# Running-max pass of the attention: causal-chunk mask moved from TensorE to VectorE, units regrouped into two key spans, TensorE hold matmuls removed

A Trainium2 kernel in raw Bass, reviewed for correctness before it was run.

## The reference

~~~python
import numpy as np
import jax
import jax.numpy as jnp
def _softmax(x, axis=-1):
    return jax.nn.softmax(x, axis=axis)
def _gelu(x):
    return jax.nn.gelu(x, approximate=True)
def _silu(x):
    return jax.nn.silu(x)
def _sigmoid(x):
    return jax.nn.sigmoid(x)
def _layernorm(x, axis=-1, eps=1e-05):
    m = jnp.mean(x, axis=axis, keepdims=True)
    v = jnp.var(x, axis=axis, keepdims=True)
    return (x - m) / jnp.sqrt(v + eps)
def _scatter_add(tgt, idx, src, axis=0):
    return tgt.at[idx].add(src)
def _segment_sum(src, seg, n):
    return jax.ops.segment_sum(src, seg, n)
kernel_name = 'mk_seq_postln_d1_jaxref_r8_e9314e'
def setup_inputs(seed: int=0):
    np.random.seed(seed)
    _w = jnp.asarray
    def _L0_attn_setup():
        import jax, jax.numpy as jnp
        import numpy as np
        CHUNK = 64
        HEADS = 16
        def _chunk_mask(T, cs):
            idx = jnp.arange(T)
            blk = idx // cs * cs
            qb = blk[:, None]
            kb = blk[None, :]
            masked = (qb >= kb) & (idx[None, :] - idx[:, None] - 2 * (kb - qb) >= 1)
            return masked
        key = jax.random.key(seed)
        ks = jax.random.split(key, 6)
        B, T, C = (2, 256, 128)
        w = 0.02
        return {'x': jax.random.normal(ks[0], (B, T, C), jnp.float32), 'Wq': jax.random.normal(ks[1], (C, C), jnp.float32) * w, 'bq': jnp.zeros((C,), jnp.float32), 'Wk': jax.random.normal(ks[2], (C, C), jnp.float32) * w, 'bk': jnp.zeros((C,), jnp.float32), 'Wv': jax.random.normal(ks[3], (C, C), jnp.float32) * w, 'bv': jnp.zeros((C,), jnp.float32), 'Wo': jax.random.normal(ks[4], (C, C), jnp.float32) * w, 'bo': jnp.zeros((C,), jnp.float32), 'attn_scale': jnp.full((1,), 1.0 / np.sqrt(C // HEADS), jnp.float32)}
    _L0_attn_in = _L0_attn_setup()
    def _L0_ffn_setup():
        import jax, jax.numpy as jnp
        import numpy as np
        H = 128
        I = 64
        E = 32
        TOP_K = 6
        N_GROUP = 8
        TOPK_GROUP = 4
        SCALE = 2.5
        N_SHARED = 2
        SI = I * N_SHARED
        B, S = (2, 128)
        key = jax.random.key(seed)
        ks = jax.random.split(key, 8)
        x = jax.random.normal(ks[0], (B, S, H), jnp.float32)
        gate_weight = jax.random.normal(ks[1], (E, H), jnp.float32) * 0.02
        e_score_correction_bias = jax.random.normal(ks[2], (E,), jnp.float32) * 0.01
        experts_gate_up = jax.random.normal(ks[3], (E, 2 * I, H), jnp.float32) * 0.02
        experts_down = jax.random.normal(ks[4], (E, H, I), jnp.float32) * 0.02
        shared_gate_w = jax.random.normal(ks[5], (SI, H), jnp.float32) * 0.02
        shared_up_w = jax.random.normal(ks[6], (SI, H), jnp.float32) * 0.02
        shared_down_w = jax.random.normal(ks[7], (H, SI), jnp.float32) * 0.02
        return {'x': x, 'gate_weight': gate_weight, 'e_score_correction_bias': e_score_correction_bias, 'experts_gate_up': experts_gate_up, 'experts_down': experts_down, 'shared_gate_w': shared_gate_w, 'shared_up_w': shared_up_w, 'shared_down_w': shared_down_w}
    _L0_ffn_in = _L0_ffn_setup()
    _d = {'L0_attn_x': _L0_attn_in['x'], 'L0_attn_Wq': _L0_attn_in['Wq'], 'L0_attn_bq': _L0_attn_in['bq'], 'L0_attn_Wk': _L0_attn_in['Wk'], 'L0_attn_bk': _L0_attn_in['bk'], 'L0_attn_Wv': _L0_attn_in['Wv'], 'L0_attn_bv': _L0_attn_in['bv'], 'L0_attn_Wo': _L0_attn_in['Wo'], 'L0_attn_bo': _L0_attn_in['bo'], 'L0_attn_attn_scale': _L0_attn_in['attn_scale'], 'L0_ffn_gate_weight': _L0_ffn_in['gate_weight'], 'L0_ffn_e_score_correction_bias': _L0_ffn_in['e_score_correction_bias'], 'L0_ffn_experts_gate_up': _L0_ffn_in['experts_gate_up'], 'L0_ffn_experts_down': _L0_ffn_in['experts_down'], 'L0_ffn_shared_gate_w': _L0_ffn_in['shared_gate_w'], 'L0_ffn_shared_up_w': _L0_ffn_in['shared_up_w'], 'L0_ffn_shared_down_w': _L0_ffn_in['shared_down_w']}
    _x0 = _d['L0_attn_x']
    _d['L0_attn_x'] = jax.random.normal(jax.random.fold_in(jax.random.key(seed), 1), (2, 1024, 128), dtype=_x0.dtype)
    del _x0
    return _d
def reference(L0_attn_x, L0_attn_Wq, L0_attn_bq, L0_attn_Wk, L0_attn_bk, L0_attn_Wv, L0_attn_bv, L0_attn_Wo, L0_attn_bo, L0_attn_attn_scale, L0_ffn_gate_weight, L0_ffn_e_score_correction_bias, L0_ffn_experts_gate_up, L0_ffn_experts_down, L0_ffn_shared_gate_w, L0_ffn_shared_up_w, L0_ffn_shared_down_w):
    def _L0_attn_ref(x, Wq, bq, Wk, bk, Wv, bv, Wo, bo, attn_scale):
        import jax, jax.numpy as jnp
        import numpy as np
        CHUNK = 64
        HEADS = 16
        def _chunk_mask(T, cs):
            idx = jnp.arange(T)
            blk = idx // cs * cs
            qb = blk[:, None]
            kb = blk[None, :]
            masked = (qb >= kb) & (idx[None, :] - idx[:, None] - 2 * (kb - qb) >= 1)
            return masked
        B, T, C = x.shape
        H = HEADS
        D = C // H
        q = (x @ Wq.T + bq).reshape(B, T, H, D)
        k = (x @ Wk.T + bk).reshape(B, T, H, D)
        v = (x @ Wv.T + bv).reshape(B, T, H, D)
        scores = jnp.einsum('bqhd,bkhd->bhqk', q, k) * attn_scale[0]
        mask = _chunk_mask(T, CHUNK)
        scores = jnp.where(mask[None, None], -jnp.inf, scores)
        attn = jax.nn.softmax(scores, axis=-1)
        out = jnp.einsum('bhqk,bkhd->bqhd', attn, v).reshape(B, T, C)
        return out @ Wo.T + bo
    def _L0_ffn_ref(x, gate_weight, e_score_correction_bias, experts_gate_up, experts_down, shared_gate_w, shared_up_w, shared_down_w):
        import jax, jax.numpy as jnp
        import numpy as np
        H = 128
        I = 64
        E = 32
        TOP_K = 6
        N_GROUP = 8
        TOPK_GROUP = 4
        SCALE = 2.5
        N_SHARED = 2
        SI = I * N_SHARED
        B, S = (2, 128)
        b, s, h = x.shape
        xf = x.reshape(-1, h)
        T = xf.shape[0]
        logits = xf.astype(jnp.float32) @ gate_weight.astype(jnp.float32).T
        scores = jax.nn.sigmoid(logits)
        sfc = scores + e_score_correction_bias[None, :]
        gs = E // N_GROUP
        group_scores = sfc.reshape(T, N_GROUP, gs).max(axis=-1)
        _, gidx = jax.lax.top_k(group_scores, TOPK_GROUP)
        gmask = jnp.zeros((T, N_GROUP), bool).at[jnp.arange(T)[:, None], gidx].set(True)
        smask = jnp.repeat(gmask, gs, axis=1)
        masked = jnp.where(smask, sfc, 0.0)
        _, topk_idx = jax.lax.top_k(masked, TOP_K)
        tw = jnp.take_along_axis(scores, topk_idx, axis=1)
        tw = tw / (tw.sum(-1, keepdims=True) + 1e-20)
        tw = (tw * SCALE).astype(xf.dtype)
        combine = jnp.zeros((T, E), xf.dtype).at[jnp.arange(T)[:, None], topk_idx].add(tw)
        def expert_step(acc, inp):
            gu, dn, c = inp
            g = xf @ gu[:I].T
            u = xf @ gu[I:].T
            o = jax.nn.silu(g) * u @ dn.T
            return (acc + c[:, None] * o, None)
        routed, _ = jax.lax.scan(expert_step, jnp.zeros_like(xf), (experts_gate_up, experts_down, combine.T))
        sh = jax.nn.silu(xf @ shared_gate_w.T) * (xf @ shared_up_w.T)
        shared_out = sh @ shared_down_w.T
        return (routed + shared_out).reshape(b, s, h)
    x = L0_attn_x
    x = _layernorm(x + _L0_attn_ref(x, L0_attn_Wq, L0_attn_bq, L0_attn_Wk, L0_attn_bk, L0_attn_Wv, L0_attn_bv, L0_attn_Wo, L0_attn_bo, L0_attn_attn_scale), axis=-1)
    x = _layernorm(x + _L0_ffn_ref(x, L0_ffn_gate_weight, L0_ffn_e_score_correction_bias, L0_ffn_experts_gate_up, L0_ffn_experts_down, L0_ffn_shared_gate_w, L0_ffn_shared_up_w, L0_ffn_shared_down_w), axis=-1)
    return x
_drawn_inputs = setup_inputs
def setup_inputs(seed=0):
    import zlib
    import numpy as np
    out = dict(_drawn_inputs(seed))
    spreads = {'L0_attn_bq': (0.0, 0.8),
     'L0_attn_bk': (0.0, 0.8),
     'L0_attn_bv': (0.0, 0.384),
     'L0_attn_bo': (0.0, 0.1)}
    factors = {'L0_attn_Wq': 8.0,
     'L0_attn_Wk': 8.0,
     'L0_attn_Wv': 8.0,
     'L0_ffn_gate_weight': 8.0,
     'L0_ffn_e_score_correction_bias': 8.0,
     'L0_ffn_experts_gate_up': 8.0,
     'L0_ffn_experts_down': 8.0,
     'L0_ffn_shared_gate_w': 8.0,
     'L0_ffn_shared_up_w': 8.0,
     'L0_ffn_shared_down_w': 8.0}
    for name, (base, spread) in spreads.items():
        noise = np.random.default_rng([zlib.crc32(name.encode()), seed]).standard_normal(out[name].shape)
        drawn = base * np.exp(spread * noise) if base else spread * noise
        out[name] = jnp.asarray(drawn.astype(out[name].dtype))
    for name, factor in factors.items():
        out[name] = (out[name] * factor).astype(out[name].dtype)
    return out
~~~

## The kernel before

This version passed the check below.

Parts that the change does not touch are left out, as marked.

~~~python
import concourse.bass as bass
from concourse import mybir
from concourse.alu_op_type import AluOpType as ALU
from contextlib import ExitStack
P = 128
B, T, C = 2, 1024, 128
HEADS, D = 16, 8
CHUNK = 64
E, I, TOP_K = 32, 64, 6
N_GROUP, TOPK_GROUP = 8, 4
ROUTE_SCALE = 2.5
EPS = 1e-5
BANK = 512
NTOK = B * T
NT = NTOK // P
NC = NTOK // BANK
KT = T // P
HG = 4
GPB = HEADS // HG
NG = B * GPB
STRIP = P // HG
NS = 4
RAW = 4
NPAIR = E // 2
WIDE_G = N_GROUP + 8 - TOPK_GROUP
WIDE_E = E + 8 - TOP_K
NU = NPAIR + 1
ROWS = 48
K_EXP = ROWS + 3
ROW_HALF = P // 2
PAIRS = HG // 2
ONES = float.fromhex("0x1.007f000000000p+0")
def max_units(qts):
    units = []
    for qt in qts:
        k0, n = P * qt, T - P * qt
        for part, most in ((0, P), (1, BANK), (2, BANK)):
            m = min(n, most)
            if m:
                units += [(js, qt, k0, m, part) for js in ([(0, 1), (2, 3)] if 2 * m <= BANK else [(0,), (2,), (1,), (3,)])]
            k0, n = k0 + m, n - m
    return units
BLOCKS = [(0, 7), (0, 3), (0, 6), (0, 2), (0, 5), (0, 1), (0, 4), (0, 0), (1, 7), (1, 6), (1, 5), (1, 4)]
QH = T // BANK
HALF = KT // QH
SLOTS = 4
def width(b):
    qh, kt = BLOCKS[b]
    return min(BANK, P * (kt + 1) - BANK * qh)
def masked(b):
    qh, kt = BLOCKS[b]
    return kt // HALF == qh
def exp_units():
    units = []
    for b in range(len(BLOCKS)):
# ... lines 56 to 58 left out
EXPU = exp_units()
NE = len(EXPU)
NB = len(BLOCKS)
SPLIT_FROM = NG - 1
LOW, HIGH = range(KT // QH - 1, -1, -1), range(KT - 1, KT // QH - 1, -1)
MAXU = [max_units([*LOW, *HIGH] if g_ >= SPLIT_FROM else [*HIGH, *LOW]) for g_ in range(NG)]
NM = len(MAXU[0])
NLOW = len(max_units(LOW))
EXPS_UP_TO = [sum(u[0] <= b for u in EXPU) for b in range(NB)]
MASKS_UP_TO = [sum(masked(c) for c in range(b + 1)) for b in range(NB)]
NMASK = MASKS_UP_TO[-1]
HALF_END = {0: 7, 1: NB - 1}
TOPS = [(g_, h_) for g_ in range(NG) for h_ in ((0, 1) if g_ >= SPLIT_FROM else (None,))]
def top_of(g, qh):
    return TOPS.index((g, qh if g >= SPLIT_FROM else None))
QUAD = 4
HOLD = 10
CHUNK_STEPS = ([("out", t) for t in range(QUAD)] + [("turn", 0), ("proj", 0), ("stat", 0), ("aggr", 0), ("norm", 0),
                                                   ("x1T", 0), ("logit", 0)]
               + [("route", t) for t in range(8)] + [("comb", 0)])
ON_BANK = ("unit", "top", "out", "turn", "proj", "x1T", "logit", "comb")
ROUTED = CHUNK_STEPS.index(("route", 0))
def max_steps():
    steps = []
    for g in range(NG):
        for n in range(NM):
            steps.append(("unit", g, n))
            if n == TOP_AFTER and g:
                steps.append(("top", len(TOPS_BEFORE[g]) - 1, 0))
# ... lines 88 to 93 left out
TOP_AFTER = 3
CHUNK_LAG = 4.5
TOPS_BEFORE = [[t for t in TOPS if t[0] < g_] for g_ in range(NG)]
MSEQ = max_steps()
MAX_AT = {step: r for r, step in enumerate(step for step in MSEQ if step[0] in ON_BANK)}
RSEQ = list(MAX_AT)
RING, RING0 = 3, 5
LOOP_FIRST = {1: ROUTED, 2: 0, 3: 0}
LOOP_BASE = {1: 0, 2: 3, 3: 18}
STEP_AT = dict(zip(CHUNK_STEPS, [0, 1, 2, 3, 5, 7, 9, 10, 12, 12, 14, *range(16, 24), 24]))
LOOP = []
# ... lines 105 to 108 left out
LOOP_BANKED = [step for _, step in LOOP if step[0] in ON_BANK]
LOOP_BANKS = (4, 5)
LAST = -3e38
FIRST_FILLS = 7
FILLS = ([("w", u) for u in range(NU - 5)] + [("x", t) for t in range(QUAD)] + [("w", u) for u in range(NU - 5, NU)])
def attention_order():
# ... lines 115 to 223 left out
    while any(i[k] < len(s) for k, s in streams.items()):
# ... lines 225 to 232 left out
        when, _, k = min(now, key=lambda c: c[1]) if now else min(ready)
        t = max(t, when)
        if k == "e":
            g, n = ev[i[k]]
            b, pairs, m = EXPU[n]
            t += len(pairs) * max(m / 2.4 + 25, 110)
            e_done[g, n] = t
            todo["act"].append(("x", g, n, t + hop, 2 * len(pairs) * m / 1.2 + 170))
        elif k == "m":
            kind, g, n = step = MSEQ[i[k]]
            if kind == "unit":
                js, _, _, m, part = MAXU[g][n]
                t += len(js) * max(m / 2.4 + 10, 105) + 120 * (part == 0)
                dve = max(dve, t + hop) + len(js) * m / 0.96 + 125
                read[step] = m_done[g, n] = dve
                if n in (NLOW - 1, NM - 1):
                    dve += 300
            elif kind == "top":
                t += 150
                todo["act"].append(("top", g, 0, t + hop, 300))
            else:
                t += {"out": 330, "turn": 330, "proj": 1000, "x1T": 330, "logit": 900, "comb": 330}.get(kind, 0)
                if kind in ("turn", "logit", "comb", "x1T"):
                    todo["act"].append((kind, g, n, t + hop, 620))
                ready_at = t + hop + (1000 if kind == "x1T" else 0)
                if kind in on_dve:
# ... lines 259 to 278 left out
CHUNK_KINDS = ("turn", "x1T", "logit", "comb")
def build(nc, a, out):
    f32, bf16, f32r = mybir.dt.float32, mybir.dt.bfloat16, mybir.dt.float32r
    ACT, AX = mybir.ActivationFunctionType, mybir.AxisListType
    ctx = ExitStack()
    with ctx:
        def sb(name, shape, dt):
            return ctx.enter_context(nc.sbuf_tensor(name, shape, dt))
        def sem(name):
            return ctx.enter_context(nc.semaphore(name))
# ... lines 289 to 291 left out
        bq, bk, bqs = (sb(n, [P, 1], f32) for n in ("bq", "bk", "bqs"))
        scale = sb("scale", [P, 1], f32)
        bob, ebias = sb("bob", [P, C], f32), sb("ebias", [P, E], f32)
        gate_w = sb("gate_w", [P, E], f32)
        gate_hi, gate_lo = sb("gate_hi", [P, E], f32r), sb("gate_lo", [P, E], f32r)
        w_raw = sb("w_raw", [P, RAW, 2 * P], f32)
        w_hi, w_lo = (sb(n, [P, NU, 2 * P], f32r) for n in ("w_hi", "w_lo"))
        w_down = sb("w_down", [P, NU, P], f32)
        x = sb("x", [P, NT, C], f32)
        Vg = sb("Vg", [P, 2, KT, HG, STRIP], f32)
        rows_q = sb("rows_q", [P, NS, PAIRS * T], bf16)
        rows_k = sb("rows_k", [P, NS, PAIRS * T], bf16)
        mx = sb("mx", [P, 2, 3, HG * KT], f32)
        mxj = sb("mxj", [P, 2, HG * KT], f32)
        tops = sb("tops", [HG * KT, P], f32)
        mh = sb("mh", [HG * KT, 3, P], bf16)
        mr = sb("mr", [HG * KT, P], f32)
        bvb = sb("bvb", [P, C], f32)
        combT = sb("combT", [E, 2, BANK], f32)
        work = sb("work", [P, 1152], f32)
        yy = sb("yy", [P, 2, QUAD, C], f32)
        comb_rows = sb("comb_rows", [P, 4, BANK], f32)
        oT = sb("oT", [P, NG, T], f32)
        rec = sb("rec", [P, 2, HEADS], f32)
        stats = sb("stats", [P, NT, 6], f32)
# ... lines 317 to 319 left out
        with ExitStack() as early:
            def first(name, shape, dt):
                return early.enter_context(nc.sbuf_tensor(name, shape, dt))
            xT, V = first("xT", [P, NTOK], f32), first("V", [P, NT, C], f32)
            wq, wk, wv = (first(n, [P, C], f32) for n in ("wq", "wk", "wv"))
            first("filler", [P, 5 * C], f32)
            probs = first("probs", [P, SLOTS, HG, BANK], f32)
        x1hi, x1lo = (sb(n, [P, NTOK], f32r) for n in ("x1hi", "x1lo"))
        att, attT = ([sb(n, [P, QUAD * C], f32)[:, :], yy[:, at, :, :].rearrange("p t c -> p (t c)")]
                     for at, n in enumerate(("att", "attT")))
        sg, hh, au, moT = (v[:, s, :].bitcast(f32).rearrange("p (b n) -> p b n", b=2)
                           for s in range(2) for v in (rows_q, rows_k))
        q32 = oT[:, 0, :].rearrange("p (s n) -> p s n", s=2)
        r32 = oT[:, 1, :].rearrange("p (s n) -> p s n", s=2)
        parts = oT[:, 2:8, :].rearrange("p a b -> p (a b)").bitcast(bf16).rearrange("p (s h n) -> p s h n", h=3,
                                                                                    n=BANK)
        at = [0]
        def piece_of(n):
            at[0] += n
            return work[:, at[0] - n:at[0]]
        sc, sfc, comb, *ex = (piece_of(QUAD * E) for _ in range(5))
        comb3 = comb.rearrange("p (t e) -> p t e", e=E)
        gs, g_rest = (piece_of(QUAD * WIDE_G).rearrange("p (t g) -> p t g", g=WIDE_G) for _ in range(2))
        msk, rest = (piece_of(QUAD * WIDE_E).rearrange("p (t e) -> p t e", e=WIDE_E) for _ in range(2))
        keep = piece_of(QUAD * N_GROUP).rearrange("p (t g) -> p t g", g=N_GROUP)
        g8, m8 = (piece_of(QUAD * 8).rearrange("p (t k) -> p t k", k=8) for _ in range(2))
        CB = 4
        ps = ctx.enter_context(nc.psum_tensor("ps", [P, 8 * BANK], f32))
        def bank(n, cols=BANK, at=0):
            return ps[:, n * BANK + at:n * BANK + at + cols]
        wq_loaded = sem("wq_loaded")
# ... lines 351 to 364 left out
        parts_ready = sem("parts_ready")
        rest_split_steps = sem("rest_split_steps")
        rest_ready = sem("rest_ready")
        q_stored = [sem("q_stored_0"), sem("q_stored_1")]
        k_stored = [sem("k_stored_0"), sem("k_stored_1")]
        v_projected = sem("v_projected")
        v_ready = sem("v_ready")
        ones_set = sem("ones_set")
        rows_loaded = [sem(f"rows_loaded_{n}") for n in range(NS)]
        max_rows_loaded = [sem(f"max_rows_loaded_{n}") for n in range(NS)]
        late_rows_loaded = [sem(f"late_rows_loaded_{n}") for n in range(NS)]
        max_set = sem("max_set")
        max_scores = sem("max_scores")
        max_read = sem("max_read")
        max_joined = sem("max_joined")
        tops_turned = sem("tops_turned")
        tops_copied = sem("tops_copied")
        max_split_steps = sem("max_split_steps")
        max_rest = sem("max_rest")
        max_split = sem("max_split")
        exp_scores = sem("exp_scores")
        exps_ready = sem("exps_ready")
        values_ready = sem("values_ready")
        values_used = sem("values_used")
        output_copied = sem("output_copied")
# ... lines 390 to 433 left out
        VALUES = 4
        PROJ = (4, 5, 6, 7, 0, 1, 2, 3)
        VPROJ = (4, 5, 6, 7)
# ... lines 437 to 440 left out
        def wait_reader(eng, step):
            kind, g, n = step
            if kind == "unit":
                eng.wait_ge(max_read, NM * g + n + 1)
            elif kind == "top":
                eng.wait_ge(tops_copied, g + 1)
# ... lines 447 to 480 left out
        ACC, BACK = 6, 7
        BACK_AT = {32: 0, 38: 1, 55: 2}
        SUM_AT = {at + 2: n for at, n in BACK_AT.items()}
        STORE_AT = {at + 9: n for at, n in SUM_AT.items() if n < NC - 2}
# ... lines 485 to 504 left out
        def _(sp):
            def load_chunk(n):
                sp.dma_start(xT[:, n * BANK:(n + 1) * BANK],
                             a["xT"][:, n * BANK:(n + 1) * BANK]).then_inc(xT_loaded[n], 16)
            load_chunk(0)
            sp.dma_start(wq[:, :], a["wqT"]).then_inc(wq_loaded, 16)
            sp.dma_start(wk[:, :], a["wkT"]).then_inc(wk_loaded, 16)
            for n in range(1, NC):
                load_chunk(n)
            sp.dma_start(wv[:, :], a["wvT"]).then_inc(attn_consts_loaded, 16)
            sp.dma_start(bvb[:, :], a["bv"].to_broadcast([P, C])).then_inc(attn_consts_loaded, 16)
            sp.dma_start(ident[:, :], a["ident"]).then_inc(attn_consts_loaded, 16)
            def store_parts(n):
# ... lines 518 to 543 left out
            def store_max(t):
                (g, qh), s = TOPS[t], TOPS[t][0] % NS
                sp.wait_ge(max_split, t + 1)
                if qh is None:
                    for f in range(2):
                        for h in range(3):
                            at = ROW_HALF * f + ROWS + h
                            sp.dma_start(rows_q[at:at + 1, s, :],
                                         mh[PAIRS * KT * f:PAIRS * KT * (f + 1), h, :]).then_inc(max_rows_loaded[s], 16)
                else:
                    for f in range(2):
                        store_half(sp, t, f)
            def load_consts():
                sp.dma_start(x[:, :, :], a["x"].rearrange("(n p) c -> p n c", p=P)).then_inc(tail_consts_loaded, 16)
                sp.dma_start(wo[:, :], a["woT"]).then_inc(tail_consts_loaded, 16)
                sp.dma_start(bob[:, :], a["bo"].to_broadcast([P, C])).then_inc(tail_consts_loaded, 16)
                sp.dma_start(gate_w[:, :], a["gateT"]).then_inc(tail_consts_loaded, 16)
                sp.dma_start(ebias[:, :], a["ebias"].to_broadcast([P, E])).then_inc(tail_consts_loaded, 16)
                sp.dma_start(w_down[:, :, :], a["unitT"][:, :, 2 * P:]).then_inc(down_loaded, 16)
            def store_output(n):
# ... lines 564 to 580 left out
            for n in range(NC):
                sp.wait_ge(comb_stored[n], 16)
                for u in range(NPAIR):
# ... lines 584 to 589 left out
                    for e in range(2):
                        sp.dma_start(comb_rows[e * I:(e + 1) * I, p % CB, :],
                                     a["weights"][2 * u + e:2 * u + e + 1, n * BANK:(n + 1) * BANK]
                                     .to_broadcast([I, BANK])).then_inc(comb_rows_loaded[p % CB], 16)
            store_output(NC - 2)
            store_output(NC - 1)
            for s in range(2):
                sp.wait_ge(out_stored[s], 16 * NC // 2)
        @block.gpsimd
        def _(pool):
            for s in range(NS):
                pool.memset(rows_k[:, s, :].bitcast(f32), ONES).then_inc(ones_set, 1)
            pool.memset(half[:, :], -0.5).then_inc(consts_set, 1)
            pool.memset(Vg[:, :, :, :, :], 0.0).then_inc(consts_set, 1)
            pool.wait_ge(consts_set, 2)
            pool.memset(Vg[:, :, :, :, D:D + 1], 1.0).then_inc(consts_set, 1)
            pool.wait_ge(consts_set, 3)
            def values(g):
                pool.wait_ge(v_ready, 2 * (g // GPB + 1))
                if g >= 2:
                    pool.wait_ge(values_used, NB * (g - 1))
                c0 = (g % GPB) * STRIP
                src = V[:, (g // GPB) * KT:(g // GPB + 1) * KT, c0:c0 + STRIP]
                bias = bvb[:, c0:c0 + STRIP].unsqueeze(1).to_broadcast([P, KT, STRIP])
                pool.tensor_tensor(Vg[:, g % 2, :, :, 0:D], src.rearrange("p k (j d) -> p k j d", d=D),
                                   bias.rearrange("p k (j d) -> p k j d", d=D), ALU.add).then_inc(values_ready, 1)
                pool.wait_ge(values_ready, g + 1)
            def mask(g, b):
# ... lines 618 to 622 left out
                pool.affine_select(out=first_chunk, in_=first_chunk, compare_op=ALU.is_ge, fill=0.0, base=0,
                                   pattern=[[0, HG], [-2 * P, 2], [1, CHUNK]], channel_multiplier=-1).then_inc(squares_masked, 1)
                k = 2 * (NMASK * g + MASKS_UP_TO[b] - 1)
                pool.wait_ge(squares_masked, k + 1)
                pool.affine_select(out=second_chunk, in_=second_chunk, compare_op=ALU.is_ge, fill=0.0, base=0,
                                   pattern=[[0, HG], [1, CHUNK]], channel_multiplier=-1).then_inc(squares_masked, 1)
                pool.wait_ge(squares_masked, k + 2)
            def split_top(t):
# ... lines 631 to 635 left out
                pool.wait_ge(max_split_steps, 3 * t + 1)
                pool.tensor_tensor(mr[r, :], tops[r, :], mh[r, 0, :], ALU.add).then_inc(max_split_steps, 1)
                pool.wait_ge(max_split_steps, 3 * t + 2)
                pool.tensor_scalar(mh[r, 1, :], mr[r, :], -1.0, None, ALU.mult).then_inc(max_split_steps, 1)
                pool.wait_ge(max_split_steps, 3 * t + 3)
                pool.tensor_tensor(mr[r, :], mr[r, :], mh[r, 1, :], ALU.add).then_inc(max_rest, 1)
                pool.wait_ge(max_rest, t + 1)
                pool.tensor_scalar(mh[r, 2, :], mr[r, :], -1.0, None, ALU.mult).then_inc(max_split, 1)
# ... lines 644 to 665 left out
            def bias_x(q):
                pool.wait_ge(tail_consts_loaded, 16 * 5)
                quad = x[:, QUAD * q:QUAD * (q + 1), :]
                pool.tensor_tensor(quad, quad, bob[:, :].unsqueeze(1).to_broadcast([P, QUAD, C]),
                                   ALU.add).then_inc(x_biased, 1)
                pool.wait_ge(x_biased, q + 1)
            for n in (6, 7):
# ... lines 673 to 689 left out
        def _(act):
            act.dma_start(bq[:, :], a["bq"]).then_inc(biases_loaded, 16)
            act.dma_start(scale[:, :], a["attn_scale"].to_broadcast([P, 1])).then_inc(biases_loaded, 16)
            act.dma_start(bk[:, :], a["bk"]).then_inc(biases_loaded, 16)
            act.dma_start(identb[:, :], a["ident_bf16"]).then_inc(masks_loaded, 16)
            act.dma_start(mask_qk[:, :], a["mask_qk"]).then_inc(masks_loaded, 16)
            act.wait_ge(biases_loaded, 48)
            act.activation(bqs[:, :], bq[:, :], ACT.Copy, scale=scale[:, 0:1]).then_inc(bq_scaled, 1)
# ... lines 698 to 705 left out
            def copy_values(n):
                act.wait_ge(v_projected, n + 1)
                act.copy(V[:, 4 * n:4 * n + 4, :],
                         bank(VPROJ[n]).rearrange("p (t c) -> p t c", c=C)).then_inc(v_ready, 1)
            for n in range(5):
                copy_projection(n)
# ... lines 712 to 721 left out
            def exponentials(g, n):
# ... lines 723 to 731 left out
                else:
                    dst = dst[:, :, pairs[0], :]
                act.activation(dst, src, ACT.Exp).then_inc(exps_ready, 1)
            def copy_output(g, h):
                act.wait_ge(values_used, NB * g + HALF_END[h] + 1)
                act.copy(oT[:, g, h * BANK:(h + 1) * BANK], bank(VALUES)).then_inc(output_copied, 1)
            def copy_tops(t):
                act.wait_ge(tops_turned, t + 1)
# ... lines 740 to 743 left out
            def tail_step(kind, n, i):
                src = step_bank((kind, n, i))
                if kind == "turn":
                    act.wait_ge(out_by_channel, n + 1)
                    act.copy(attT[n % 2], src).then_inc(attT_copied, 1)
                elif kind == "x1T":
                    act.wait_ge(x1_by_channel, n + 1)
                    act.copy(x1hi[:, n * BANK:(n + 1) * BANK], src).then_inc(x1_high, 1)
                elif kind == "logit":
                    act.wait_ge(logits_ready, n + 1)
                    if n >= 2:
                        act.wait_ge(comb_ready, n - 1)
                    act.activation(ex[n % 2], src[:, 0:QUAD * E], ACT.Exp, scale=-1.0).then_inc(logits_exped, 1)
                elif kind == "comb":
                    act.wait_ge(comb_by_expert, n + 1)
                    if n >= 2:
                        act.wait_ge(comb_stored[n - 2], 16)
                    act.copy(combT[:, n % 2, :], src[0:E, :]).then_inc(comb_copied, 1)
                    act.wait_ge(comb_copied, n + 1)
                    act.dma_start(a["weights"][:, n * BANK:(n + 1) * BANK],
                                  combT[:, n % 2, :]).then_inc(comb_stored[n], 16)
            def silu(i):
                act.wait_ge(gates_ready, i + 1)
                if i >= 2:
                    wait_read(act, i - 2)
                act.activation(sg[:, i % 2, :], bank(i % 2), ACT.Silu).then_inc(silu_ready, 1)
            for kind, g, n in act_order:
                if kind == "x":
# ... lines 772 to 781 left out
            def expert_sum(n):
                act.wait_ge(down_done, NU * (n + 1))
                if n >= 2:
                    act.wait_ge(sum_by_token, n - 1)
                act.copy(moT[:, n % 2, :], bank(ACC)).then_inc(sum_copied, 1)
            for i in range(NC * NU + 1):
                if i >= NU and i % NU == 2:
# ... lines 789 to 796 left out
        def _(dve):
            dve.memset(mx[:, :, :, :], LAST).then_inc(max_set, 1)
            for n in range(6):
                s = n % 2
                dve.wait_ge(proj_copied, 2 * n + 2)
                dve.tensor_tensor(r32[:, s, :], q32[:, s, :], parts[:, n, 0, :], ALU.subtract).then_inc(split_steps, 1)
                dve.wait_ge(split_steps, 2 * n + 1)
                dve.tensor_copy(parts[:, n, 1, :], r32[:, s, :]).then_inc(split_steps, 1)
                dve.wait_ge(split_steps, 2 * n + 2)
                dve.tensor_tensor(parts[:, n, 2, :], r32[:, s, :], parts[:, n, 1, :],
                                  ALU.subtract).then_inc(parts_ready, 1)
            dve.wait_ge(max_set, 1)
            def max_unit(g, n):
                js, qt, _, m, part = MAXU[g][n]
                m_ = mx[:, g % 2, part, :]
                dve.wait_ge(max_scores, NM * g + n + 1)
                per = len(js)
                heads = slice(js[0], js[0] + per)
                if g < SPLIT_FROM:
                    to = m_.rearrange("p (j q) -> p j q", j=HG)[:, heads, qt]
                else:
                    to = m_.rearrange("p (h j q) -> p h j q", h=QH, j=HG)[:, qt // HALF, heads, qt % HALF]
                src = step_bank(("unit", g, n), per * m).rearrange("p (j m) -> p j m", j=per)
                dve.tensor_reduce(to, src, AX.X, ALU.max).then_inc(max_read, 1)
            def join(t):
                g, qh = TOPS[t]
                dve.wait_ge(max_read, NM * g + (NLOW if qh == 0 else NM))
                if g >= 2:
                    dve.wait_ge(tops_turned, len(TOPS_BEFORE[g - 1]))
                cols = top_columns(t)
                dve.tensor_reduce(mxj[:, g % 2, cols], mx[:, g % 2, :, cols].rearrange("p a c -> p c a"), AX.X,
                                  ALU.max).then_inc(max_joined, 1)
            def split_gate():
                dve.wait_ge(tail_consts_loaded, 16 * 6 - 16)
                dve.tensor_copy(gate_hi[:, :], gate_w[:, :]).then_inc(gate_split, 1)
                dve.wait_ge(gate_split, 1)
# ... lines 833 to 837 left out
            def output(n, i):
# ... lines 839 to 845 left out
                if t == 0:
                    dve.wait_ge(v_ready, NC)
                dve.tensor_tensor(att[n % 2][:, i * C:(i + 1) * C].rearrange("p (h d) -> p h d", d=D), o[:, :, 0:D],
                                  rec[:, t % 2, :].unsqueeze(2).to_broadcast([P, HEADS, D]),
                                  ALU.mult).then_inc(att_ready, 1)
            def residual(n):
# ... lines 852 to 854 left out
                quad = x[:, QUAD * n:QUAD * (n + 1), :]
                dve.tensor_tensor(quad, src.rearrange("p (t c) -> p t c", c=C), quad, ALU.add).then_inc(residual_added, 1)
            def statistics(n):
                dve.wait_ge(residual_added, n + 1)
                for t in range(QUAD * n, QUAD * (n + 1)):
                    dve.bn_stats(stats[:, t, :], x[:, t, :]).then_inc(stats_ready, 1)
            def aggregate(n, before):
# ... lines 862 to 865 left out
                quad = slice(QUAD * n, QUAD * (n + 1))
                dve.tensor_scalar(ve[:, quad], mv[:, quad, 1], EPS, None, ALU.add).then_inc(var_ready, 1)
            def first_norm(n):
                dve.wait_ge(rstd_ready, n + 1)
# ... lines 870 to 872 left out
            def x1_low(n):
# ... lines 874 to 876 left out
                cols = slice(n * BANK, (n + 1) * BANK)
                dve.tensor_tensor(x1lo[:, cols], src, x1hi[:, cols], ALU.subtract).then_inc(x1_low_ready, 1)
            sc3, sfc3 = (v.rearrange("p (t e) -> p t e", e=E) for v in (sc, sfc))
            per = E // N_GROUP
            by_token = [P, QUAD, E]
            def router(b, n):
                if n == 0:
                    dve.wait_ge(logits_exped, b + 1)
                    if b == 0:
                        dve.memset(gs[:, :, N_GROUP:], LAST).then_inc(router_steps, 1)
                        dve.memset(msk[:, :, E:], LAST).then_inc(router_steps, 1)
                        dve.wait_ge(router_steps, steps_before(2) + 2)
                    dve.tensor_scalar(ex[b % 2], ex[b % 2], 1.0, None, ALU.add).then_inc(router_steps, 1)
                    dve.wait_ge(router_steps, steps_before(1) + 1)
                    dve.reciprocal(sc, ex[b % 2]).then_inc(router_steps, 1)
                    steps_before(1)
                elif n == 1:
                    dve.wait_ge(router_steps, steps_before(1))
                    dve.tensor_tensor(sfc3, sc3, ebias[:, :].unsqueeze(1).to_broadcast(by_token),
                                      ALU.add).then_inc(router_steps, 1)
                    dve.wait_ge(router_steps, steps_before(1))
                    dve.tensor_reduce(gs[:, :, 0:N_GROUP], sfc.rearrange("p (t g e) -> p t g e", e=per, g=N_GROUP),
                                      AX.X, ALU.max).then_inc(router_steps, 1)
                elif n == 2:
                    dve.wait_ge(router_steps, steps_before(QUAD))
                    for t in range(QUAD):
                        dve.max(g8[:, t, :], gs[:, t, 0:N_GROUP]).then_inc(router_steps, 1)
                elif n == 3:
                    dve.wait_ge(router_steps, steps_before(1))
                    dve.memset(g8[:, :, TOPK_GROUP:], LAST).then_inc(router_steps, 1)
                    dve.wait_ge(router_steps, steps_before(QUAD))
                    for t in range(QUAD):
                        dve.match_replace(g_rest[:, t, :], g8[:, t, :], gs[:, t, :], LAST).then_inc(router_steps, 1)
                    dve.wait_ge(router_steps, steps_before(1))
                    dve.tensor_tensor(keep, gs[:, :, 0:N_GROUP], g_rest[:, :, 0:N_GROUP],
# ... lines 912 to 934 left out
                elif n == 7:
                    dve.wait_ge(router_steps, steps_before(1))
                    dve.tensor_reduce(csum[:, :], comb3, AX.X, ALU.add).then_inc(router_steps, 1)
                    dve.wait_ge(router_steps, steps_before(1))
                    dve.tensor_scalar(csum[:, :], csum[:, :], 1e-20, None, ALU.add).then_inc(router_steps, 1)
                    dve.wait_ge(router_steps, steps_before(1))
                    dve.reciprocal(cs2[:, :], csum[:, :]).then_inc(router_steps, 1)
# ... lines 942 to 971 left out
            def second_sum(n):
# ... lines 973 to 975 left out
                dve.tensor_tensor(yy[:, n % 2, :, :], bank(BACK).rearrange("p (t c) -> p t c", c=C),
                                  x[:, QUAD * n:QUAD * (n + 1), :], ALU.add).then_inc(y_summed, 1)
            def second_norm(n, step):
                if step == 0:
# ... lines 980 to 1018 left out
        def _(pe):
            pe.wait_ge(wq_loaded, 16)
            for n in range(2 * NC):
# ... lines 1022 to 1024 left out
                    pe.wait_ge(xT_loaded[n // 2], 16)
                n4 = n // 2
                pe.matmul(bank(PROJ[n]), (wq, wk)[n % 2][:, :], xT[:, n4 * BANK:(n4 + 1) * BANK],
                          start=True, stop=True).then_inc(proj_done, 1)
            pe.wait_ge(attn_consts_loaded, 16 * 3)
            for n in range(NC):
                pe.wait_ge(proj_copied, 2 * n + 2)
                for t in range(4):
                    tt = 4 * n + t
                    mm = pe.matmul(bank(VPROJ[n], P, t * P), xT[:, tt * P:(tt + 1) * P], wv[:, :], start=True, stop=True)
                mm.then_inc(v_projected, 1)
            pe.wait_ge(masks_loaded, 32)
            pe.wait_ge(v_ready, 1)
            for _ in range(HOLD):
                pe.matmul(bank(VALUES), wq[:, :], xT[:, 0:BANK], start=True, stop=True)
            def max_step(kind, g, n):
                r = MAX_AT[kind, g, n]
                if kind == "unit" and n == 0:
                    pe.wait_ge(rows_loaded[g % NS], 192 * (g // NS + 1))
                if r < RING:
                    pe.wait_ge(v_ready, VPROJ.index(RING0 + r) + 1)
                else:
                    wait_reader(pe, RSEQ[r - RING])
                if kind == "top":
                    group, qh = TOPS[g]
                    pe.wait_ge(max_joined, g + 1)
                    pe.transpose(step_bank((kind, g, n), P)[0:top_rows(g), :], mxj[:, group % 2, top_columns(g)],
                                 ident[:, :]).then_inc(tops_turned, 1)
                    return
                if kind != "unit":
                    tail_step(kind, g, n)
                    return
                js, qt, k0, m, part = MAXU[g][n]
                s, dst = g % NS, step_bank((kind, g, n), len(js) * m)
                if part == 0:
                    pe.matmul(dst.rearrange("p (j m) -> p j m", m=m), identb[:, :],
                              mask_qk[:, :].unsqueeze(1).to_broadcast([P, len(js), P]), start=True, stop=False)
                for at, j in enumerate(js):
                    f, p = ROW_HALF * (j // PAIRS), j % PAIRS * T
                    mm = pe.matmul(dst[:, at * m:(at + 1) * m], rows_q[f:f + ROWS, s, p + qt * P:p + (qt + 1) * P],
                                   rows_k[f:f + ROWS, s, p + k0:p + k0 + m], start=part > 0,
                                   stop=part > 0 or at == len(js) - 1)
                mm.then_inc(max_scores, 1)
            def tail_step(kind, n, i):
                dst = step_bank((kind, n, i))
                b, q = n // QH, n % QH
                if kind == "out":
                    if i == 0:
                        pe.wait_ge(output_copied, QH * (GPB * (b + 1) - 1) + q + 1)
                    t = QUAD * q + i
                    for g in range(GPB):
                        mm = pe.transpose(dst[:, g * P:(g + 1) * P], oT[:, b * GPB + g, t * P:(t + 1) * P],
                                          ident[:, :])
                    mm.then_inc(out_by_token, 1)
                elif kind == "turn":
                    pe.wait_ge(att_ready, QUAD * (n + 1))
                    for t in range(QUAD):
                        mm = pe.transpose(dst[:, t * P:(t + 1) * P], att[n % 2][:, t * C:(t + 1) * C], ident[:, :])
                    mm.then_inc(out_by_channel, 1)
                elif kind == "proj":
                    pe.wait_ge(attT_copied, n + 1)
                    pe.wait_ge(tail_consts_loaded, 16 * 5)
                    for t in range(QUAD):
                        mm = pe.matmul(dst[:, t * P:(t + 1) * P], attT[n % 2][:, t * P:(t + 1) * P], wo[:, :],
                                       start=True, stop=True)
                    mm.then_inc(projected, 1)
                elif kind == "x1T":
                    pe.wait_ge(x1_normed, QUAD * (n + 1))
                    for t in range(QUAD):
                        mm = pe.transpose(dst[:, t * P:(t + 1) * P], x[:, QUAD * n + t, :], ident[:, :])
                    mm.then_inc(x1_by_channel, 1)
                elif kind == "logit":
                    pe.wait_ge(x1_low_ready, n + 1)
                    pe.wait_ge(gate_split, 2)
                    for t in range(QUAD):
# ... lines 1100 to 1103 left out
                        mm = pe.matmul(o, x1lo[:, cols], gate_hi[:, :], start=False, stop=True)
                    mm.then_inc(logits_ready, 1)
                else:
                    pe.wait_ge(comb_ready, n + 1)
                    for t in range(QUAD):
                        mm = pe.transpose(dst[0:E, t * P:(t + 1) * P], comb3[:, t, :], ident[:, :])
                    mm.then_inc(comb_by_expert, 1)
            def exp_unit(g, n):
                s = g % NS
# ... lines 1113 to 1122 left out
                for a_, p in enumerate(pairs):
                    for f in range(2):
                        r = slice(ROW_HALF * f, ROW_HALF * f + K_EXP)
                        mm = pe.matmul(bank((NE * g + n) % 2 * 2 + f, m, a_ * m),
                                       rows_k[r, s, p * T + kt * P:p * T + (kt + 1) * P],
                                       rows_q[r, s, p * T + qh * BANK:p * T + qh * BANK + m], start=True, stop=True)
                mm.then_inc(exp_scores, 1)
            def values(g, b):
                qh, kt = BLOCKS[b]
# ... lines 1132 to 1139 left out
                for j in range(HG):
                    mm = pe.matmul(ps[STRIP * j:STRIP * (j + 1), VALUES * BANK:VALUES * BANK + m],
                                   Vg[:, g % 2, kt, j, :], probs[:, (NB * g + b) % SLOTS, j, 0:m],
                                   start=kt == KT - 1, stop=b == HALF_END[qh],
                                   tile_position=(0, STRIP * j), skip_group_check=True)
                mm.then_inc(values_used, 1)
            def up(i):
                n, u = i // NU, i % NU
                cols = slice(n * BANK, (n + 1) * BANK)
                for half_, dst, ready in ((0, bank(i % 2), gates_ready), (1, bank(2 + i % 2), ups_ready)):
# ... lines 1150 to 1155 left out
                    pe.matmul(dst, w_hi[:, u, w], x1lo[:, cols], start=False, stop=False)
                    pe.matmul(dst, w_lo[:, u, w], x1hi[:, cols], start=False, stop=True).then_inc(ready, 1)
            for kind, g, n in pe_order:
                if kind == "e":
# ... lines 1160 to 1215 left out
def kernel(**inputs):
# ... lines 1217 to 1247 left out
    for name, array in arrays.items():
        array = np.ascontiguousarray(array)
        feeds[f"in_{name}"] = array
        a[name] = nc.dram_tensor(f"in_{name}", array.shape, mb.dt.from_np(array.dtype), kind="ExternalInput").ap()
    a["scratch"] = nc.dram_tensor("scratch", (2, B, 3, C, T), mb.dt.bfloat16).ap()
    a["weights"] = nc.dram_tensor("weights", (E, NTOK), mb.dt.float32).ap()
    out = nc.dram_tensor("out", (NTOK, C), mb.dt.float32, kind="ExternalOutput").ap()
# ... lines 1255 to 1258 left out
~~~

## The change

The max pass finds each query's largest unmasked score before the exponentials. The change cuts each query tile's keys into at most two spans of up to 512 instead of a 128-wide masked block plus two spans, so a group takes 40 units instead of 48. For single-head diagonal units VectorE adds a prepared fp32 mask and takes the max in one `tensor_tensor_reduce`. Only the short tiles (`qt >= PE_MASKS`) keep a paired layout with the mask accumulated by TensorE, and the `HOLD` filler matmuls are dropped.

~~~diff
--- before.py
+++ after.py
@@ -33,14 +33,16 @@
 def max_units(qts):
     units = []
     for qt in qts:
         k0, n = P * qt, T - P * qt
-        for part, most in ((0, P), (1, BANK), (2, BANK)):
+        for part, most in ((0, BANK), (1, BANK)):
             m = min(n, most)
             if m:
-                units += [(js, qt, k0, m, part) for js in ([(0, 1), (2, 3)] if 2 * m <= BANK else [(0,), (2,), (1,), (3,)])]
+                paired = 2 * m <= BANK and (part or qt >= PE_MASKS)
+                units += [(js, qt, k0, m, part) for js in ([(0, 1), (2, 3)] if paired else [(0,), (2,), (1,), (3,)])]
             k0, n = k0 + m, n - m
     return units
+PE_MASKS = 6
 BLOCKS = [(0, 7), (0, 3), (0, 6), (0, 2), (0, 5), (0, 1), (0, 4), (0, 0), (1, 7), (1, 6), (1, 5), (1, 4)]
 QH = T // BANK
 HALF = KT // QH
 SLOTS = 4
@@ -71,9 +73,8 @@
 TOPS = [(g_, h_) for g_ in range(NG) for h_ in ((0, 1) if g_ >= SPLIT_FROM else (None,))]
 def top_of(g, qh):
     return TOPS.index((g, qh if g >= SPLIT_FROM else None))
 QUAD = 4
-HOLD = 10
 CHUNK_STEPS = ([("out", t) for t in range(QUAD)] + [("turn", 0), ("proj", 0), ("stat", 0), ("aggr", 0), ("norm", 0),
                                                    ("x1T", 0), ("logit", 0)]
                + [("route", t) for t in range(8)] + [("comb", 0)])
 ON_BANK = ("unit", "top", "out", "turn", "proj", "x1T", "logit", "comb")
@@ -241,10 +242,10 @@
         elif k == "m":
             kind, g, n = step = MSEQ[i[k]]
             if kind == "unit":
                 js, _, _, m, part = MAXU[g][n]
-                t += len(js) * max(m / 2.4 + 10, 105) + 120 * (part == 0)
-                dve = max(dve, t + hop) + len(js) * m / 0.96 + 125
+                t += len(js) * (max(m / 2.4 + 10, 105) + 105 * (part == 0 and len(js) > 1))
+                dve = max(dve, t + hop) + len(js) * m / 0.96 + (155 if part == 0 else 125)
                 read[step] = m_done[g, n] = dve
                 if n in (NLOW - 1, NM - 1):
                     dve += 300
             elif kind == "top":
@@ -300,9 +301,10 @@
         x = sb("x", [P, NT, C], f32)
         Vg = sb("Vg", [P, 2, KT, HG, STRIP], f32)
         rows_q = sb("rows_q", [P, NS, PAIRS * T], bf16)
         rows_k = sb("rows_k", [P, NS, PAIRS * T], bf16)
-        mx = sb("mx", [P, 2, 3, HG * KT], f32)
+        mx = sb("mx", [P, 2, 2, HG * KT], f32)
+        score_mask = sb("score_mask", [P, BANK], f32)
         mxj = sb("mxj", [P, 2, HG * KT], f32)
         tops = sb("tops", [HG * KT, P], f32)
         mh = sb("mh", [HG * KT, 3, P], bf16)
         mr = sb("mr", [HG * KT, P], f32)
@@ -328,8 +330,9 @@
         att, attT = ([sb(n, [P, QUAD * C], f32)[:, :], yy[:, at, :, :].rearrange("p t c -> p (t c)")]
                      for at, n in enumerate(("att", "attT")))
         sg, hh, au, moT = (v[:, s, :].bitcast(f32).rearrange("p (b n) -> p b n", b=2)
                            for s in range(2) for v in (rows_q, rows_k))
+        masked_scores = comb_rows[:, 0, :]
         q32 = oT[:, 0, :].rearrange("p (s n) -> p s n", s=2)
         r32 = oT[:, 1, :].rearrange("p (s n) -> p s n", s=2)
         parts = oT[:, 2:8, :].rearrange("p a b -> p (a b)").bitcast(bf16).rearrange("p (s h n) -> p s h n", h=3,
                                                                                     n=BANK)
@@ -373,8 +376,9 @@
         rows_loaded = [sem(f"rows_loaded_{n}") for n in range(NS)]
         max_rows_loaded = [sem(f"max_rows_loaded_{n}") for n in range(NS)]
         late_rows_loaded = [sem(f"late_rows_loaded_{n}") for n in range(NS)]
         max_set = sem("max_set")
+        mask_set = sem("mask_set")
         max_scores = sem("max_scores")
         max_read = sem("max_read")
         max_joined = sem("max_joined")
         tops_turned = sem("tops_turned")
@@ -599,8 +603,12 @@
         def _(pool):
             for s in range(NS):
                 pool.memset(rows_k[:, s, :].bitcast(f32), ONES).then_inc(ones_set, 1)
             pool.memset(half[:, :], -0.5).then_inc(consts_set, 1)
+            pool.memset(score_mask[:, :], 0.0).then_inc(mask_set, 1)
+            pool.wait_ge(mask_set, 1)
+            pool.wait_ge(masks_loaded, 32)
+            pool.tensor_copy(score_mask[:, 0:P], mask_qk[:, :]).then_inc(mask_set, 1)
             pool.memset(Vg[:, :, :, :, :], 0.0).then_inc(consts_set, 1)
             pool.wait_ge(consts_set, 2)
             pool.memset(Vg[:, :, :, :, D:D + 1], 1.0).then_inc(consts_set, 1)
             pool.wait_ge(consts_set, 3)
@@ -805,8 +813,9 @@
                 dve.wait_ge(split_steps, 2 * n + 2)
                 dve.tensor_tensor(parts[:, n, 2, :], r32[:, s, :], parts[:, n, 1, :],
                                   ALU.subtract).then_inc(parts_ready, 1)
             dve.wait_ge(max_set, 1)
+            dve.wait_ge(mask_set, 2)
             def max_unit(g, n):
                 js, qt, _, m, part = MAXU[g][n]
                 m_ = mx[:, g % 2, part, :]
                 dve.wait_ge(max_scores, NM * g + n + 1)
@@ -816,9 +825,13 @@
                     to = m_.rearrange("p (j q) -> p j q", j=HG)[:, heads, qt]
                 else:
                     to = m_.rearrange("p (h j q) -> p h j q", h=QH, j=HG)[:, qt // HALF, heads, qt % HALF]
                 src = step_bank(("unit", g, n), per * m).rearrange("p (j m) -> p j m", j=per)
-                dve.tensor_reduce(to, src, AX.X, ALU.max).then_inc(max_read, 1)
+                if part == 0 and per == 1:
+                    dve.tensor_tensor_reduce(masked_scores[:, 0:m], src[:, 0, :], score_mask[:, 0:m], 1.0, LAST, ALU.add,
+                                             ALU.max, to).then_inc(max_read, 1)
+                else:
+                    dve.tensor_reduce(to, src, AX.X, ALU.max).then_inc(max_read, 1)
             def join(t):
                 g, qh = TOPS[t]
                 dve.wait_ge(max_read, NM * g + (NLOW if qh == 0 else NM))
                 if g >= 2:
@@ -1033,11 +1046,8 @@
                     tt = 4 * n + t
                     mm = pe.matmul(bank(VPROJ[n], P, t * P), xT[:, tt * P:(tt + 1) * P], wv[:, :], start=True, stop=True)
                 mm.then_inc(v_projected, 1)
             pe.wait_ge(masks_loaded, 32)
-            pe.wait_ge(v_ready, 1)
-            for _ in range(HOLD):
-                pe.matmul(bank(VALUES), wq[:, :], xT[:, 0:BANK], start=True, stop=True)
             def max_step(kind, g, n):
                 r = MAX_AT[kind, g, n]
                 if kind == "unit" and n == 0:
                     pe.wait_ge(rows_loaded[g % NS], 192 * (g // NS + 1))
@@ -1055,16 +1065,15 @@
                     tail_step(kind, g, n)
                     return
                 js, qt, k0, m, part = MAXU[g][n]
                 s, dst = g % NS, step_bank((kind, g, n), len(js) * m)
-                if part == 0:
-                    pe.matmul(dst.rearrange("p (j m) -> p j m", m=m), identb[:, :],
-                              mask_qk[:, :].unsqueeze(1).to_broadcast([P, len(js), P]), start=True, stop=False)
                 for at, j in enumerate(js):
                     f, p = ROW_HALF * (j // PAIRS), j % PAIRS * T
+                    by_pe = part == 0 and len(js) > 1
                     mm = pe.matmul(dst[:, at * m:(at + 1) * m], rows_q[f:f + ROWS, s, p + qt * P:p + (qt + 1) * P],
-                                   rows_k[f:f + ROWS, s, p + k0:p + k0 + m], start=part > 0,
-                                   stop=part > 0 or at == len(js) - 1)
+                                   rows_k[f:f + ROWS, s, p + k0:p + k0 + m], start=True, stop=not by_pe)
+                    if by_pe:
+                        mm = pe.matmul(dst[:, at * m:at * m + P], identb[:, :], mask_qk[:, :], start=False, stop=True)
                 mm.then_inc(max_scores, 1)
             def tail_step(kind, n, i):
                 dst = step_bank((kind, n, i))
                 b, q = n // QH, n % QH
~~~

## The check

The check is the build for the chip, then a run in the instruction-level simulator with its race detector on. The run must end, and the outputs must be finite and agree with the reference within bounds. The ways it can end:

A. it passes
B. a data race: two accesses to the same memory (SBUF, PSUM or DRAM) that nothing orders, a PSUM bank conflict among them
C. a semaphore race: a wait that different increments can meet, or an increment or clear that is not ordered with a wait and can change what the wait sees
D. deadlock or hang: instructions wait on each other for ever, whether the build finds the cycle, the simulator stops, or the run times out
E. NaN or inf turns up in an output or on the way
F. wrong values: finite, but they differ from the reference by more than the check allows
G. a read of memory that was never written or still holds another tile's data, or an access out of bounds
H. the build refuses the kernel: no space, an operand or instruction that the hardware rules do not allow, or a check of the builder such as low-precision accumulation
I. the chip stops the program with an error

## The review, before the run

**Unit counts.** With two spans, qt 0 to 7 give 8, 8, 6, 6, 4, 4, 2 and 2 units, so `NM` is 40 for every group and `NLOW` is 28. The waits `NM * g + n + 1`, and `NLOW` or `NM` in `join`, are symbolic and match one `max_read` increment per unit on both branches. `PE_MASKS` is defined before `MAXU` calls `max_units`.

**`masked_scores = comb_rows[:, 0, :]`.** This place deserves the least trust. DVE writes it as a discarded output, and later SP DMAs expert weights into the same bytes. SP's program order should protect these bytes: `store_max` waits on `max_split`, and its calls must lie in the hidden lines before the `comb_stored` loop. The last `max_split` follows pool, `tops_copied`, `tops_turned`, `max_joined` and DVE's own wait for all `max_read`. Every scratch write is therefore complete first.

Consecutive diagonal units also overwrite the scratch with no wait between them. The ring orders only units three steps apart. These are two writes by one in-order engine, nothing reads them, and the `max_read` counts already assume in-order completion. The old `HOLD` matmuls overwrote one bank in the same manner and passed, though on TensorE. A detector that demands a wait for same-engine write-after-write would object here.

**`score_mask`.** Pool zeroes it, waits `mask_set` 1, waits `masks_loaded` 32 (two DMAs of 16), copies the bf16 mask into columns 0 to 127, and reaches `mask_set` 2. DVE waits for 2. The ACT queue issues those DMAs at its start, so there is no cycle. The zero tail covers m up to 512.

**`tensor_tensor_reduce`.** It has one PSUM input and one SBUF input, fp32 throughout. `to` is `[P, 1]` in both layouts because `heads` has length one. The fold starts from `LAST`, which is neutral for max. The positional order (scale, initial value, two ops, accumulator) fits the arguments but cannot be confirmed from the text.

**PSUM groups in paired units.** Each head runs its scores with `start=True`, then the mask over its first 128 columns with `start=False, stop=True`. The second head's start clears the bank's written bits but not its data, as the Trainium skill's "PSUM — Partial Sum Buffer" page states. The first head's group is already finished, so nothing is lost. For m = 256 the stop covers only half the columns. The old code also stopped on part of a started region and passed.

**`mx` with two parts.** Part 1 keeps `LAST` for qt ≥ 4 in ordinary groups. Group 7 uses another column layout, so its upper half picks up group 5's part-1 values in columns 16–19 and 24–27. From the visible lines, the old version had the same stale columns across parts 1 and 2. A shift that is too large cancels in softmax. Scores have a spread near 4, so underflow of every term is unlikely.

**Removed wait.** PE no longer waits `v_ready` 1 for bank 4. The first unit waits `v_ready` 2, and `values` depends on pool, which also waited for 2. The first write to `VALUES` stays ordered after the V copy.

**Space.** `score_mask` adds 2048 bytes per partition and `mx` loses 256. Summing the visible tensors gives about 207 KiB, counting the early scope and 1536 bytes assumed for `ident`, `wo`, `identb` and `mask_qk`. The usable size is about 208 KiB. The other hidden tensors look like a few hundred bytes, so it fits narrowly. Reusing `comb_rows` avoids a second 2 KiB.

**Schedule.** The orders come from an event model whose changed lines alter durations only. Dependencies are unchanged, and the ring still uses three banks.

**Numerics.** The mask covers the same 128 diagonal columns, and the other columns receive an added zero. The max is only a shift.

Chances: A 0.68, B 0.14, C 0.02, D 0.03, E 0.01, F 0.03, G 0.01, H 0.07, I 0.01.

Forecast: A.

## The result

The version failed with a data race.

~~~text
RaceCondition: Single-core race (core 0)
WRITE(comb_rows) without proper synchronization with prior op WRITE(comb_rows) which is DVE instruction #24, but this WRITE is only synchronized with DVE instructions through #22.
Prior Instruction I-1994 : DVE TENSOR_TENSOR_REDUCE_ADD_MAX wait:S[max_scores]>=5 out=[dt.float32@comb_rows_set:[[2048, 128], [1, 384]], dt.float32@mx_set+5:[[128, 128], [8, 1]]] in=[dt.float32@ps_set+3072:[[4096, 128], [1, 384]], dt.float32@score_mask_set:[[512, 128], [1, 384]], -300000000000000000000000000000000000000, 1] isa_opcode=174 verify=True op_name=TENSOR_TENSOR_REDUCE_ADD_MAX rd1_en=True subdim=0 shape=CustomDveShape.TTSS imm2=0.0 row=1 perf_max=0 stateful=False 
Current Instruction I-1996 : DVE TENSOR_TENSOR_REDUCE_ADD_MAX wait:S[max_scores]>=6 out=[dt.float32@comb_rows_set:[[2048, 128], [1, 384]], dt.float32@mx_set+21:[[128, 128], [8, 1]]] in=[dt.float32@ps_set+3584:[[4096, 128], [1, 384]], dt.float32@score_mask_set:[[512, 128], [1, 384]], -300000000000000000000000000000000000000, 1] isa_opcode=174 verify=True op_name=TENSOR_TENSOR_REDUCE_ADD_MAX rd1_en=True subdim=0 shape=CustomDveShape.TTSS imm2=0.0 row=1 perf_max=0 stateful=False 
~~~

## The repair

A later version passed the same check. Against the failing version:

~~~diff
--- before.py
+++ after.py
@@ -325,19 +325,20 @@
             xT, V = first("xT", [P, NTOK], f32), first("V", [P, NT, C], f32)
             wq, wk, wv = (first(n, [P, C], f32) for n in ("wq", "wk", "wv"))
             first("filler", [P, 5 * C], f32)
             probs = first("probs", [P, SLOTS, HG, BANK], f32)
         x1hi, x1lo = (sb(n, [P, NTOK], f32r) for n in ("x1hi", "x1lo"))
         att, attT = ([sb(n, [P, QUAD * C], f32)[:, :], yy[:, at, :, :].rearrange("p t c -> p (t c)")]
                      for at, n in enumerate(("att", "attT")))
         sg, hh, au, moT = (v[:, s, :].bitcast(f32).rearrange("p (b n) -> p b n", b=2)
                            for s in range(2) for v in (rows_q, rows_k))
-        masked_scores = comb_rows[:, 0, :]
+        masked_scores = [comb_rows[:, k, :] for k in range(4)]
+        fused = [k for k, u in enumerate(u for units in MAXU for u in units) if u[4] == 0 and len(u[0]) == 1]
         q32 = oT[:, 0, :].rearrange("p (s n) -> p s n", s=2)
         r32 = oT[:, 1, :].rearrange("p (s n) -> p s n", s=2)
         parts = oT[:, 2:8, :].rearrange("p a b -> p (a b)").bitcast(bf16).rearrange("p (s h n) -> p s h n", h=3,
                                                                                     n=BANK)
         at = [0]
         def piece_of(n):
             at[0] += n
             return work[:, at[0] - n:at[0]]
         sc, sfc, comb, *ex = (piece_of(QUAD * E) for _ in range(5))
@@ -821,19 +822,22 @@
                 dve.wait_ge(max_scores, NM * g + n + 1)
                 per = len(js)
                 heads = slice(js[0], js[0] + per)
                 if g < SPLIT_FROM:
                     to = m_.rearrange("p (j q) -> p j q", j=HG)[:, heads, qt]
                 else:
                     to = m_.rearrange("p (h j q) -> p h j q", h=QH, j=HG)[:, qt // HALF, heads, qt % HALF]
                 src = step_bank(("unit", g, n), per * m).rearrange("p (j m) -> p j m", j=per)
                 if part == 0 and per == 1:
-                    dve.tensor_tensor_reduce(masked_scores[:, 0:m], src[:, 0, :], score_mask[:, 0:m], 1.0, LAST, ALU.add,
+                    k = fused.index(NM * g + n)
+                    if k >= 4:
+                        dve.wait_ge(max_read, fused[k - 4] + 1)
+                    dve.tensor_tensor_reduce(masked_scores[k % 4][:, 0:m], src[:, 0, :], score_mask[:, 0:m], 1.0, LAST, ALU.add,
                                              ALU.max, to).then_inc(max_read, 1)
                 else:
                     dve.tensor_reduce(to, src, AX.X, ALU.max).then_inc(max_read, 1)
             def join(t):
                 g, qh = TOPS[t]
                 dve.wait_ge(max_read, NM * g + (NLOW if qh == 0 else NM))
                 if g >= 2:
                     dve.wait_ge(tops_turned, len(TOPS_BEFORE[g - 1]))
                 cols = top_columns(t)
~~~

## Why

**The fault.** The change gives every fused unit a second output that nobody wants: `dve.tensor_tensor_reduce(masked_scores[:, 0:m], ...)`. That output always starts at the same bytes, because `masked_scores = comb_rows[:, 0, :]`. The old `dve.tensor_reduce(to, src, AX.X, ALU.max)` wrote only `to`, and neighbouring units' cells of `mx` do not overlap.

**Which units.** Group 0 takes its query tiles as 7, 6, 5, 4 and then the low ones, since `MAXU` uses `[*HIGH, *LOW]` below `SPLIT_FROM`. Tiles 7 and 6 are paired and give units 0 to 3. Tile 5 has m = 1024 − 640 = 384 and gives four single-head units, 4 to 7, with heads in the order 0, 2, 1, 3.

The message shows the first two of these. `wait:S[max_scores]>=5` is unit 4, and `mx_set+5` is head 0, tile 5. `wait:S[max_scores]>=6` is unit 5, and `mx_set+21` is 2·8 + 5, head 2, tile 5. Both write 384 columns from the start of `comb_rows`.

**What ordered them.** Unit 5 waits only on `max_scores` 6. Before TensorE computed unit 5 it ran `wait_reader(pe, RSEQ[r - RING])` with r = 5 and RING = 3, so it waited for `max_read` 3, the end of unit 2. Here the PSUM ring therefore proves completion three units back and no nearer.

The numbers agree. DVE issues one memset and 18 split instructions, so unit 0 is its 20th instruction, unit 2 its 22nd and unit 4 its 24th. The tool says "DVE instruction #24" and "only synchronized with DVE instructions through #22". Being on one engine did not count as order.

**The repair.** `masked_scores = [comb_rows[:, k, :] for k in range(4)]` and `masked_scores[k % 4]` spread the scratch over four rows, and `fused` numbers the fused units across all groups. From the fifth on, `dve.wait_ge(max_read, fused[k - 4] + 1)` waits until the unit that last used the row has finished. Unit index u raises `max_read` to u + 1, so the value is right.

This is a real order between the two writes, so it cures the unordered overwrite and does not merely hide it. No line of the repair concerns anything else.

The rows and the wait overlap in effect. The fourth fused unit back is at least four units back, which the ring of three already covers. By the visible lines four rows alone would be ordered; that is not run. One row with a wait on the previous fused unit's `max_read` should also be ordered, at the price of waiting for each unit before the next; not run.

**What is not settled.** The failing run stopped at its first race. The repaired version passed the whole check, so the build's space, the operand order, the paired PSUM groups and the later reuse of `comb_rows` met it too. The speed of either form is not shown.

## On a chip

Probably only the checker objects: no visible line reads the discarded scores before later DMAs replace them, and within a group each unit's result goes to its own cell of `mx`. The Trainium skill's page "VectorE: DVE Perf Modes" measures stale same-engine reads after writes without a semaphore, but it reports no harm from two writes that nobody reads. No run on a chip is shown.

## The review in hindsight

The review named the right place and the right mechanism, then chose another letter. It wrote "Consecutive diagonal units also overwrite the scratch with no wait between them. The ring orders only units three steps apart", which is what the tool reported. It even said a detector demanding such a wait "would object here", yet gave B 0.14.

The step that went wrong is the dismissal: "These are two writes by one in-order engine, nothing reads them", backed by the `HOLD` matmuls, "though on TensorE". It was assumed that what passed for TensorE carries over to VectorE.

The kernel's own lines pointed the other way. The change has `pool.memset(score_mask[:, :], 0.0)`, then `pool.wait_ge(mask_set, 1)`, then a copy into the same columns. The Pool code waits `consts_set` 2 between two memsets of `Vg`. On DVE, `dve.wait_ge(router_steps, steps_before(1))` stands before `dve.memset(g8[:, :, TOPK_GROUP:], LAST)`, after `dve.max` wrote `g8`; a memset reads nothing. The review quoted the first of these waits for another purpose and did not ask why it was there.

## What to carry to other kernels

When a plain reduction becomes a fused instruction with a full-width output, treat the discarded output as a buffer like any other: find its previous writer and the wait that covers it. The race detector here rejected two VectorE writes to one scratch with no wait between them that covered the first, although no visible line reads the scores. Count how far back existing waits reach: a PSUM ring of three proved completion three units back, so one scratch row with no wait of its own was too few, while four rows with a wait on the row's last user passed.
